# A change to a kernel

A Trainium2 kernel in raw Bass for eight cores. Each change is traced through the code before it is run; then its result is given, and at the end why.

## The inputs

From the reference program:

~~~python
kernel_name = 'mk_seq_postln_d1_jaxref_2048_bd54ba'
def setup_inputs(seed: int = 0):
    np.random.seed(seed)
    _w = jnp.asarray
    def _L0_attn_setup():
        import jax, jax.numpy as jnp
        import numpy as np
        B, T, D = (4, 2048, 2048)
        HS, NH, NG = (128, 16, 4)
        R = NH // NG
        key = jax.random.key(seed)
        ks = jax.random.split(key, 8)
        s = 0.02
        return {'x': jax.random.normal(ks[0], (B, T, D), dtype=jnp.float32), 'WQ': jax.random.normal(ks[1], (HS * NH, D), dtype=jnp.float32) * s, 'bQ': jax.random.normal(ks[2], (HS * NH,), dtype=jnp.float32) * s, 'WK': jax.random.normal(ks[3], (HS * NG, D), dtype=jnp.float32) * s, 'bK': jax.random.normal(ks[4], (HS * NG,), dtype=jnp.float32) * s, 'WV': jax.random.normal(ks[5], (HS * NG, D), dtype=jnp.float32) * s, 'bV': jax.random.normal(ks[6], (HS * NG,), dtype=jnp.float32) * s, 'proj': jax.random.normal(ks[7], (HS * NH, D), dtype=jnp.float32) * s}
    _L0_attn_in = _L0_attn_setup()
    def _L0_ffn_setup():
        import jax, jax.numpy as jnp
        import numpy as np
        HIDDEN = 2048
        INTER = 5632
        B, S = (2, 2048)
        def _ternary(key, shape):
            return jax.random.randint(key, shape, -1, 2).astype(jnp.float32)
        key = jax.random.key(seed)
        ks = jax.random.split(key, 7)
        x = jax.random.normal(ks[0], (B, S, HIDDEN), dtype=jnp.float32)
        gate_w = _ternary(ks[1], (INTER, HIDDEN))
        up_w = _ternary(ks[2], (INTER, HIDDEN))
        down_w = _ternary(ks[3], (HIDDEN, INTER))
        gate_s = jax.random.uniform(ks[4], (INTER,), minval=0.01, maxval=0.1, dtype=jnp.float32)
        up_s = jax.random.uniform(ks[5], (INTER,), minval=0.01, maxval=0.1, dtype=jnp.float32)
        down_s = jax.random.uniform(ks[6], (HIDDEN,), minval=0.01, maxval=0.1, dtype=jnp.float32)
        return {'x': x, 'gate_w': gate_w, 'up_w': up_w, 'down_w': down_w, 'gate_s': gate_s, 'up_s': up_s, 'down_s': down_s}
    _L0_ffn_in = _L0_ffn_setup()
    _d = {
        "L0_attn_x": _L0_attn_in["x"],
        "L0_attn_WQ": _L0_attn_in["WQ"],
        "L0_attn_bQ": _L0_attn_in["bQ"],
        "L0_attn_WK": _L0_attn_in["WK"],
        "L0_attn_bK": _L0_attn_in["bK"],
        "L0_attn_WV": _L0_attn_in["WV"],
        "L0_attn_bV": _L0_attn_in["bV"],
        "L0_attn_proj": _L0_attn_in["proj"],
        "L0_ffn_gate_w": _L0_ffn_in["gate_w"],
        "L0_ffn_up_w": _L0_ffn_in["up_w"],
        "L0_ffn_down_w": _L0_ffn_in["down_w"],
        "L0_ffn_gate_s": _L0_ffn_in["gate_s"],
        "L0_ffn_up_s": _L0_ffn_in["up_s"],
        "L0_ffn_down_s": _L0_ffn_in["down_s"],
    }
    _x0 = _d["L0_attn_x"]
    _d["L0_attn_x"] = jax.random.normal(jax.random.fold_in(jax.random.key(seed), 1), (2, 4096, 2048), dtype=_x0.dtype)
    del _x0
    return _d
~~~

## The kernel

This version passes the check below.

~~~python
import math
import numpy as np
import ml_dtypes
import concourse.bass as bass
import concourse.mybir as mybir
from concourse.bass_utils import run_bass_kernel_spmd
F32 = mybir.dt.float32
BF16 = mybir.dt.bfloat16
AF = mybir.ActivationFunctionType
OP = mybir.AluOpType
AX = mybir.AxisListType
D = 2048
CT = 16
DQ = 512
T = 4096
NQ = 1024
NT = 8
IT = 44
EPS = 1e-5
RSQ = math.sqrt(128.0)
NEG = -1.0e30
BASE = 16512
KB = 1024
class Prog:
    def __init__(self, nc):
        self.nc = nc
        self.sems = {}
        self.cnt = {}
        self.q = {"sync": [], "gpsimd": [], "scalar": [], "tensor": [], "vector": []}
        self.own = {"tensor": "pe", "vector": "ve", "scalar": "se", "gpsimd": "ge"}
    def sem(self, name):
        if name not in self.sems:
            self.sems[name] = self.nc.alloc_semaphore(name)
            self.cnt[name] = 0
        return name
    def op(self, eng, fn, waits=(), inc=True):
        name = self.sem(self.own[eng]) if inc else None
        self.q[eng].append((fn, [w for w in waits if w is not None], name, 1))
        if not inc:
            return None
        self.cnt[name] += 1
        return (name, self.cnt[name])
    def pe(self, fn, waits=(), inc=False):
        return self.op("tensor", fn, waits, inc)
    def ve(self, fn, waits=(), inc=True):
        return self.op("vector", fn, waits, inc)
    def se(self, fn, waits=(), inc=True):
        return self.op("scalar", fn, waits, inc)
    def dma(self, eng, fn, sem, waits=()):
        name = self.sem(sem)
        self.q[eng].append((fn, [w for w in waits if w is not None], name, 16))
        self.cnt[name] += 16
        return (name, self.cnt[name])
    def wait(self, eng, waits):
        self.q[eng].append((None, [w for w in waits if w is not None], None, 0))
    def emit(self):
        with self.nc.Block() as blk:
            for eng, items in self.q.items():
                def body(e, items=items):
                    seen = {}
                    for fn, waits, name, k in items:
                        for s, v in waits:
                            if seen.get(s, 0) < v:
                                e.wait_ge(self.sems[s], v)
                                seen[s] = v
                        if fn is not None:
                            ins = fn(e)
                            if name is not None:
                                ins.then_inc(self.sems[name], k)
                start = {"sync": blk.sync, "gpsimd": blk.gpsimd, "scalar": blk.scalar,
                                 "tensor": blk.tensor, "vector": blk.vector}[eng]
                start(body)
def build_program():
    nc = bass.Bass("TRN2", target_bir_lowering=False)
    def din(name, shape, dt=F32):
        return nc.dram_tensor(name, shape, dt, kind="ExternalInput").ap()
    xT = din("xT", [NT, 128, CT, 512])
    xq = din("xq", [NT, 128, D])
    wkd = din("wkd", [128, CT, DQ])
    wvd = din("wvd", [128, CT, DQ])
    wqd = din("wqd", [CT, 128, 4, DQ])
    prd = din("prd", [4, 4, 128, 4, 512])
    gud = din("gud", [IT, 128, 2, CT, 128])
    dnd = din("dnd", [4, 11, 128, 4, 512])
    bkd = din("bkd", [128, 4])
    bqd = din("bqd", [128, 4, 4])
    bqr = din("bqr", [4, DQ])
    bvr = din("bvr", [1, DQ])
    gsd = din("gsd", [128, IT])
    usd = din("usd", [128, IT])
    dsd = din("dsd", [1, D])
    mskd = din("mskd", [128, 512], BF16)
    idbd = din("idbd", [128, 128], BF16)
    outd = nc.dram_tensor("outd", [NQ, D], F32, kind="ExternalOutput").ap()
    x1fd = nc.dram_tensor("x1fd", [NQ, D], F32, kind="Internal").ap()
    out_r = outd.rearrange("(q p) o -> q p o", p=128)
    x1f_r = x1fd.rearrange("(q p) o -> q p o", p=128)
    x1f_c = x1fd.rearrange("(q p) o -> p q o", p=128)
    def sb(name, shape, dt, kb):
        return nc.alloc_sbuf_tensor_at(name, [128] + shape, dt, offset=BASE + int(kb * KB))
    KV = [80, 88, 96, 104, 112, 120, 24, 16]
    kT = [sb("kT%d" % j, [4, 512], BF16, KV[j]) for j in range(NT)]
    vv = [sb("vv%d" % j, [4, 512], BF16, KV[j] + 4) for j in range(NT)]
    wk = sb("wk", [CT, DQ], BF16, 0)
    wv = sb("wv", [CT, DQ], BF16, 64)
    wqs = sb("wqs", [CT, DQ], BF16, 152)
    xown = sb("xown", [CT, 512], BF16, 16)
    xown4 = [sb("xown4", [CT, 128], BF16, 192), sb("xown5", [CT, 128], BF16, 196)]
    xch = [sb("xch0", [CT, 512], BF16, 32), sb("xch1", [CT, 512], BF16, 48)]
    stg = [sb("stg%d" % i, [4, 512], F32, 168 + 8 * i) for i in range(3)]
    pjs = sb("pjs", [4, D], BF16, 128)
    qT = sb("qT", [4, NQ], BF16, 144)
    qn = sb("qn", [DQ], BF16, 205)
    LSC = [sb("lsc0", [4, 512], F32, 32), sb("lsc1", [3, 512], F32, 40)]
    LPP = [sb("lpp0", [4, 512], BF16, 184), sb("lpp1", [3, 512], BF16, 188)]
    LZN = sb("lzn", [512], BF16, 46)
    USC = sb("usc_", [8, 512], F32, 152)
    UPP = sb("upp", [8, 512], BF16, 184)
    UZN = sb("uzn", [512], BF16, 78)
    x1b = sb("x1b", [D], BF16, 74)
    y1 = [sb("y1%d" % i, [D], F32, kb) for i, kb in enumerate((168, 176, 152, 160))]
    pt = [sb("pt%d" % i, [4, 128], BF16, 192 + i) for i in range(4)]
    zT = [sb("zT%d" % i, [4, 128], BF16, 196 + i) for i in range(4)]
    x1T = [sb("x1T0", [CT, 512], BF16, 0), sb("x1T1", [CT, 512], BF16, 16)]
    gu = [sb("gu%d" % i, [2, CT, 128], BF16, 32 + 8 * i) for i in range(4)]
    hT = [sb("hT0", [IT, 512], BF16, 64), sb("hT1", [IT, 512], BF16, 108)]
    dT = [sb("dT%d" % i, [4, 512], BF16, 152 + 4 * i) for i in range(8)]
    sil = [sb("sil%d" % i, [512], F32, 200 + 2 * i) for i in range(2)]
    y2 = sb("y2", [NT, D], F32, 0)
    x1r = sb("x1r", [NT, 512], F32, 184)
    dsb = [sb("dsb0", [512], F32, 200), sb("dsb1", [512], F32, 202)]
    bvb = sb("bvb", [DQ], F32, 200)
    bqb = sb("bqb", [DQ], F32, 202)
    msk = sb("msk", [512], BF16, 204)
    o = 206.0
    def small(name, shape, dt=F32, size=4):
        nonlocal o
        t = sb(name, shape, dt, o)
        o += -(-math.prod(shape) * size // 32) * 32 / KB
        return t
    gsc = small("gsc", [IT])
    usc = small("usc", [IT])
    bkc = small("bkc", [4])
    bqc = small("bqc", [4])
    bq16 = small("bq16", [4, 4])
    idb = small("idb", [128], BF16, 2)
    mx = small("mx", [2, 8])
    nmx = small("nmx", [NT])
    sm = small("sm", [NT, 2])
    rec = small("rec", [NT])
    st = small("st", [2, 4, 6])
    mv = small("mv", [2, 2])
    ve_ = small("vpe", [2])
    lnv = small("lnv", [2])
    rstd = small("rstd", [2])
    st2 = sb("st2", [NT, 4, 6], F32, 204)
    mv2 = sb("mv2", [NT, 2], F32, 205)
    lv2 = sb("lv2", [NT, 3], F32, 205.25)
    assert o <= 207.8
    bank = [nc.alloc_psum_tensor("pb%d" % i, [128, 512], F32) for i in range(8)]
    bankb = [b[:].bitcast(BF16) for b in bank]
    P = Prog(nc)
    bf = [None] * 8
    t_wk, t_wv = [None] * CT, [None] * CT
    t_x = [[None] * CT for _ in range(NT)]
    def load_piece(dst, src, lo, hi, sem, table, waits=()):
        tk = P.dma("gpsimd", lambda e: e.dma_start(out=dst[:, lo:hi, :], in_=src[:, lo:hi, :]),
                   sem, waits)
        for ct in range(lo, hi):
            table[ct] = tk
    def load_x(j, waits):
        for p in range(4):
            load_piece(xch[j % 2], xT[j], 4 * p, 4 * p + 4, "x%d_%d" % (j % 2, p), t_x[j],
                       waits if p == 0 else ())
    cuts0 = [0, 1, 2, 4, 6, 8, 10, 12, 14, 16]
    for p, (lo, hi) in enumerate(zip(cuts0, cuts0[1:])):
        load_piece(wk, wkd, lo, hi, "wk%d" % p, t_wk)
        load_piece(xch[0], xT[0], lo, hi, "xa%d" % p, t_x[0])
        load_piece(wv, wvd, lo, hi, "wv%d" % p, t_wv)
    load_x(1, [t_x[0][12]])
    t_c = {}
    def const(nm, dst, src, waits=()):
        t_c[nm] = P.dma("sync", lambda e: e.dma_start(out=dst, in_=src), "c_" + nm, waits)
    const("bkc", bkc[:], bkd)
    const("bq16", bq16[:], bqd, [t_x[0][4]])
    for nm, dst, src in (("idb", idb[:], idbd), ("msk", msk[:], mskd), ("gsc", gsc[:], gsd),
                         ("usc", usc[:], usd), ("bvb", bvb[:], bvr.broadcast_to([128, DQ]))):
        const(nm, dst, src)
    const("bqr", stg[0][:], bqr.unsqueeze(0).broadcast_to([128, 4, DQ]), [t_x[1][15]])
    t_bqc = P.ve(lambda e: e.tensor_reduce(bqc[:], bq16[:], axis=AX.X, op=OP.add), [t_c["bq16"]])
    t_stg = [None, None, None]
    t_wq, t_pj = [None] * CT, [None] * 16
    fold_q = []
    def stage(src, table, i, dst, b, gate=None):
        tl = P.dma("sync", lambda e: e.dma_start(out=stg[b][:], in_=src), "stg%d" % b,
                   [t_stg[b], gate])
        fold_q.append((b, tl, table, i, dst))
    def fold():
        b, tl, table, i, dst = fold_q.pop(0)
        t1 = P.ve(lambda e: e.tensor_add(stg[b][:, 0:2, :], stg[b][:, 0:2, :], stg[b][:, 2:4, :]),
                  [tl])
        t_stg[b] = table[i] = P.ve(
            lambda e: e.tensor_add(dst, stg[b][:, 0, :], stg[b][:, 1, :]), [t1])
        return b
    n_wq = n_pj = 0
    def stage_wq(b, gate=None):
        nonlocal n_wq
        i = n_wq
        n_wq += 1
        stage(wqd[i], t_wq, i, wqs[:, i, :], b, gate)
    def stage_pj(b):
        nonlocal n_pj
        i = n_pj
        n_pj += 1
        g, c = i // 4, i % 4
        stage(prd[g, c], t_pj, i, pjs[:, g, c * 512:(c + 1) * 512], b)
    def folds_wq(n):
        for _ in range(n):
            b = fold()
            if n_wq < CT:
                stage_wq(b)
            else:
                stage_pj(b)
    def folds_pj(n):
        for _ in range(n):
            b = fold()
            if n_pj < 16 and not (b == 2 and n_pj >= 9):
                stage_pj(b)
    t_kT = [[None] * 4 for _ in range(NT)]
    t_vv = [None] * 32
    t_own = [None] * 6
    t_qT = [None] * NT
    t_kv = [None] * NT
    def evac_k(j, dq, bk, tm):
        t_kT[j][dq] = bf[bk] = P.se(lambda e: e.activation(
            out=kT[j][:, dq, :], in_=bank[bk][:], func=AF.Identity,
            bias=bkc[:, dq:dq + 1]), [tm, t_c["bkc"]])
    def evac_v(j, sv, bk, tm):
        t_vv[j * 4 + sv] = bf[bk] = P.ve(lambda e: e.tensor_add(
            vv[j][:, sv, :], bank[bk][:], bvb[:]), [tm, t_c["bvb"]])
    def mm_k(j, dq, ct, bk, waits, inc):
        return P.pe(lambda e: e.matmul(
            bank[bk][:], wk[:, ct, dq * 128:(dq + 1) * 128], xch[j % 2][:, ct, :],
            start=(ct == 0), stop=(ct == CT - 1)), waits, inc)
    def mm_v(j, sv, ct, bk, waits, inc):
        return P.pe(lambda e: e.matmul(
            bank[bk][:], xch[j % 2][:, ct, sv * 128:(sv + 1) * 128], wv[:, ct, :],
            start=(ct == 0), stop=(ct == CT - 1)), waits, inc)
    def k_group(j, dq, bk):
        for ct in range(CT):
            tm = mm_k(j, dq, ct, bk, [t_x[j][ct], bf[bk] if ct == 0 else None], ct == CT - 1)
        evac_k(j, dq, bk, tm)
    def v_group(j, sv, bk):
        for ct in range(CT):
            tm = mm_v(j, sv, ct, bk, [t_wv[ct], bf[bk] if ct == 0 else None], ct == CT - 1)
        evac_v(j, sv, bk, tm)
        t_kv[j] = tm
    def k_outer(j):
        for ct in range(CT):
            for dq in range(4):
                tm = mm_k(j, dq, ct, dq, [t_x[j][ct], bf[dq] if ct == 0 else None], ct == CT - 1)
                if ct == CT - 1:
                    evac_k(j, dq, dq, tm)
    def own_copy(j):
        dst = xown[:, :, j * 128:(j + 1) * 128] if j < 4 else xown4[j - 4][:]
        t_own[j] = P.ve(lambda e: e.tensor_copy(dst, xch[j % 2][:, :, 0:128]),
                        [t_x[j][ct] for ct in range(CT)])
    def kv_first():
        for ct in range(CT):
            last = ct == CT - 1
            for dq in range(4):
                tm = mm_k(0, dq, ct, dq, [t_wk[ct], t_x[0][ct]], last)
                if last:
                    evac_k(0, dq, dq, tm)
            for sv in range(4):
                tm = mm_v(0, sv, ct, 4 + sv, [t_wv[ct]], last)
                if last:
                    evac_v(0, sv, 4 + sv, tm)
        t_kv[0] = tm
        own_copy(0)
    def q_batch():
        for ct in range(CT):
            for dq in range(4):
                tm = P.pe(lambda e, ct=ct, dq=dq: e.matmul(
                    bank[dq][:], wqs[:, ct, dq * 128:(dq + 1) * 128], xown[:, ct, :],
                    start=(ct == 0), stop=(ct == CT - 1)),
                    [t_wq[ct], t_own[3], bf[dq]] if ct == 0 else [t_wq[ct]], ct == CT - 1)
                if ct == CT - 1:
                    t_qT[0] = bf[dq] = P.se(lambda e, dq=dq: e.activation(
                        out=qT[:, dq, 0:512], in_=bank[dq][:], func=AF.Identity,
                        bias=bqc[:, dq:dq + 1]), [tm, t_bqc])
        for i in range(1, 4):
            t_qT[i] = t_qT[0]
    t_qn = [None] * NT
    t_qn_free = None
    t_bqb = None
    def q_tile(i, bk):
        src = xown4[i - 4][:] if i < 6 else xch[i % 2][:, :, 0:128]
        for ct in range(CT):
            tm = P.pe(lambda e, ct=ct: e.matmul(
                bank[bk][:], src[:, ct, :], wqs[:, ct, :],
                start=(ct == 0), stop=(ct == CT - 1)),
                [bf[bk], t_wq[CT - 1], t_own[5]] if ct == 0 else (), ct == CT - 1)
        if i > 5:
            t_kv[i] = tm
        t_qn[i] = bf[bk] = P.ve(lambda e: e.tensor_add(qn[:], bank[bk][:], bqb[:]),
                                [tm, t_bqb, t_qn_free])
    def q_turn(i, bk):
        nonlocal t_qn_free
        for dq in range(4):
            tm = P.pe(lambda e, dq=dq: e.transpose(
                bankb[bk][:, dq * 128:(dq + 1) * 128], qn[:, dq * 128:(dq + 1) * 128],
                idb[:]), [bf[bk], t_qn[i], t_c["idb"]] if dq == 0 else (), dq == 3)
        t_qn_free = tm
        t_qT[i] = bf[bk] = P.se(lambda e: e.activation(
            out=qT[:, :, i * 128:(i + 1) * 128],
            in_=bankb[bk][:, 0:512].rearrange("p (d t) -> p d t", d=4), func=AF.Copy), [tm])
    kv_first()
    stage_wq(1, t_x[1][15])
    stage_wq(2)
    for j in range(1, 7):
        load_x(j + 1, [t_kv[j - 1], t_own[j - 1]])
        if j == 1:
            k_outer(j)
        else:
            for dq in range(4):
                k_group(j, dq, dq)
                if j == 6 and dq == 0:
                    q_turn(5, 6)
                    q_tile(4, 4)
                if j == 6 and dq == 1:
                    q_turn(4, 7)
        if j == 6:
            folds_pj(2)
        for sv in range(4):
            v_group(j, sv, 4 + sv)
        if j <= 5:
            own_copy(j)
        if j == 1:
            t = P.ve(lambda e: e.tensor_add(stg[0][:, 0:2, :], stg[0][:, 0:2, :], stg[0][:, 2:4, :]),
                     [t_c["bqr"]])
            t_bqb = t_stg[0] = P.ve(
                lambda e: e.tensor_add(bqb[:], stg[0][:, 0, :], stg[0][:, 1, :]), [t])
            stage_wq(0)
        if j < 5:
            folds_wq([0, 3, 4, 4, 5][j])
        if j == 5:
            folds_pj(3)
            q_batch()
            q_tile(5, 5)
            folds_pj(3)
        if j == 6:
            folds_pj(2)
    order = [3, 2, 1, 0, 7, 6, 5, 4]
    place = {i: m for m, i in enumerate(order)}
    S_BANKS, T_BANKS, Z_BANK = [2, 3], [4, 5, 7], 6
    ns = nt = npt = 0
    t_sc = {}
    t_pp = {}
    t_zn_free = None
    t_pt = [None] * 4
    t_zT = [None] * 4
    t_zTr = [None] * NT
    t_exp = [None] * NT
    t_nm = [None] * NT
    t_z = [None] * NT
    t_zn = [None] * NT
    t_x1b = [None] * NT
    t_xb_free = None
    t_st1 = [None] * NT
    t_xq = [None] * NT
    t_x1T = [None] * NT
    t_stat = [None] * NT
    t_rec = [None] * NT
    t_norm = [None] * NT
    t_n = [None] * NT
    def sc_of(i):
        return (USC, "u") if i > 3 else (LSC[(3 - i) % 2], (3 - i) % 2)
    def pp_of(i):
        return (UPP, "u") if i > 3 else (LPP[(3 - i) % 2], (3 - i) % 2)
    buf1 = [0, 1, 0, 1, 0, 1, 2, 3]
    def load_xq(m):
        i, b = order[m], buf1[m]
        w = [t_st1[order[m - 2]], t_x1b[order[m - 2]]] if 2 <= m < 6 else ([t_stg[b]] if m < 2 else [t_exp[4][-1]])
        t_xq[i] = P.dma("sync", lambda e: e.dma_start(out=y1[b][:], in_=xq[i]), "xq%d" % b,
                        [t for t in w if t is not None])
    def scores(i):
        nonlocal ns
        b = place[i] % 2
        buf, key = sc_of(i)
        for c in range(i, -1, -1):
            bk = S_BANKS[ns % 2]
            ns += 1
            for dq in range(4):
                tm = P.pe(lambda e, c=c, dq=dq, bk=bk: e.matmul(
                    bank[bk][:], qT[:, dq, i * 128:(i + 1) * 128], kT[c][:, dq, :],
                    start=(dq == 0), stop=(dq == 3 and c < i)),
                    [bf[bk], t_qT[i], t_kT[c][3]] if dq == 0 else (), dq == 3 and c < i)
            if c == i:
                tm = P.pe(lambda e, bk=bk: e.matmul(
                    bank[bk][:], idb[:], msk[:], start=False, stop=True), [t_c["msk"], t_c["idb"]], True)
            tv = bf[bk] = P.ve(lambda e, c=c, bk=bk: e.tensor_scalar(
                out=buf[:, i - c, :], in0=bank[bk][:], scalar1=1.0, scalar2=None,
                op0=OP.mult, op1=OP.max, accum_out=mx[:, b, c:c + 1]), [tm, t_sc.get(key)])
        tn = P.ve(lambda e: e.tensor_reduce(
            nmx[:, i:i + 1], mx[:, b, 0:i + 1], axis=AX.X, op=OP.max, negate=True), [tv])
        t_nm[i] = tn
    def softmax(i):
        buf, key = sc_of(i)
        pb, pkey = pp_of(i)
        tn = t_nm[i]
        n = i + 1
        cuts = [(0, (n + 1) // 2, 0), ((n + 1) // 2, n, 1)] if n > 2 else [(0, n, 0)]
        te = []
        for lo, hi, h in cuts:
            te.append(P.se(lambda e, lo=lo, hi=hi, h=h: e.activation(
                out=pb[:, lo:hi, :], in_=buf[:, lo:hi, :], func=AF.Exp,
                bias=nmx[:, i:i + 1], scale=1.0, accum_out=sm[:, i, h:h + 1]), [tn, t_pp.get(pkey)]))
        t_sc[key] = te[-1]
        t_exp[i] = [te[0] if p < cuts[0][1] else te[-1] for p in range(n)]
    def turn_p(i, c):
        nonlocal nt, npt
        pb, pkey = pp_of(i)
        bk = T_BANKS[nt % 3]
        nt += 1
        r = npt % 4
        npt += 1
        for j in range(4):
            tm = P.pe(lambda e, j=j: e.transpose(
                bankb[bk][:, j * 128:(j + 1) * 128], pb[:, i - c, j * 128:(j + 1) * 128], idb[:]),
                [bf[bk], t_exp[i][i - c]] if j == 0 else (), j == 3)
        t_pp[pkey] = tm
        tv = bf[bk] = P.se(lambda e: e.activation(
            out=pt[r][:].rearrange("p j t -> p (j t)"), in_=bankb[bk][:, 0:512], func=AF.Copy),
            [tm, t_pt[r]])
        return r, tv
    def values(i, hooks=None):
        hooks = hooks or {}
        cs = list(range(i, -1, -1))
        ready = {}
        for m in range(len(cs) + 2):
            if m < len(cs):
                ready[m] = turn_p(i, cs[m])
            if m >= 2:
                c = cs[m - 2]
                r, tv = ready[m - 2]
                for j in range(4):
                    first, last = m == 2 and j == 0, m == len(cs) + 1 and j == 3
                    tm = P.pe(lambda e, c=c, r=r, j=j, first=first, last=last: e.matmul(
                        bank[Z_BANK][:], pt[r][:, j, :], vv[c][:, j, :],
                        start=first, stop=last),
                        [tv, t_vv[c * 4 + 3], bf[Z_BANK] if first else None] if j == 0 else (), j == 3)
                t_pt[r] = tm
            if m in hooks:
                hooks[m]()
        t_z[i] = tm
        zn = UZN if i > 3 else LZN
        t_zn[i] = bf[Z_BANK] = P.ve(lambda e: e.tensor_copy(zn[:], bank[Z_BANK][:]),
                                    [tm, t_zn_free])
    def turn_z(i):
        nonlocal nt, t_zn_free
        zn = UZN if i > 3 else LZN
        bk = T_BANKS[nt % 3]
        nt += 1
        for d in range(4):
            tm = P.pe(lambda e, d=d: e.transpose(
                bankb[bk][:, d * 128:(d + 1) * 128], zn[:, d * 128:(d + 1) * 128], idb[:]),
                [bf[bk], t_zn[i]] if d == 0 else (), d == 3)
        t_zn_free = tm
        t_zTr[i] = bf[bk] = P.ve(lambda e: e.tensor_copy(
            zT[i % 4][:].rearrange("p d t -> p (d t)"), bankb[bk][:, 0:512]), [tm, t_zT[i % 4]])
    def reciprocal(i):
        if i > 1:
            t1 = P.ve(lambda e: e.tensor_scalar(
                out=rec[:, i:i + 1], in0=sm[:, i, 0:1], scalar1=sm[:, i, 1:2], scalar2=RSQ,
                op0=OP.add, op1=OP.mult), [t_exp[i][-1]])
        else:
            t1 = P.ve(lambda e: e.tensor_scalar(
                out=rec[:, i:i + 1], in0=sm[:, i, 0:1], scalar1=RSQ, scalar2=None,
                op0=OP.mult), [t_exp[i][-1]])
        t_rec[i] = P.ve(lambda e: e.reciprocal(rec[:, i:i + 1], rec[:, i:i + 1]), [t1])
    def project(i, c, pb):
        b, h = buf1[place[i]], place[i] % 2
        if c == 0:
            reciprocal(i)
        for d in range(4):
            tm = P.pe(lambda e, d=d: e.matmul(
                bank[pb][:], zT[i % 4][:, d, :], pjs[:, d, c * 512:(c + 1) * 512],
                start=(d == 0), stop=(d == 3)),
                [bf[pb], t_zTr[i], t_pj[15]] if d == 0 else (), d == 3)
        ty = bf[pb] = P.ve(lambda e: e.scalar_tensor_tensor(
            out=y1[b][:, c * 512:(c + 1) * 512], in0=bank[pb][:], scalar=rec[:, i:i + 1],
            in1=y1[b][:, c * 512:(c + 1) * 512], op0=OP.mult, op1=OP.add),
            [tm, t_rec[i], t_xq[i]])
        ts = P.ve(lambda e: e.bn_stats(out=st[:, h, c, :], in_=y1[b][:, c * 512:(c + 1) * 512]),
                  [ty])
        t_zT[i % 4] = tm
        if c == 3:
            t1 = P.ve(lambda e: e.bn_aggr(out=mv[:, h, :], in_=st[:, h].rearrange("p a s -> p (a s)")),
                      [ts])
            t_stat[i] = P.ve(lambda e: e.tensor_scalar(
                out=ve_[:, h:h + 1], in0=mv[:, h, 1:2], scalar1=float(EPS), scalar2=None, op0=OP.add),
                [t1])
    def norm_a(i):
        b, h = buf1[place[i]], place[i] % 2
        t1 = P.se(lambda e: e.activation(out=lnv[:, h:h + 1], in_=ve_[:, h:h + 1], func=AF.Ln), [t_stat[i]])
        t1 = P.se(lambda e: e.activation(out=rstd[:, h:h + 1], in_=lnv[:, h:h + 1], func=AF.Exp,
                                         scale=-0.5), [t1])
        t_n[i] = P.ve(lambda e: e.tensor_scalar(
            out=y1[b][:], in0=y1[b][:], scalar1=mv[:, h, 0:1], scalar2=rstd[:, h:h + 1],
            op0=OP.subtract, op1=OP.mult), [t1])
        t_st1[i] = P.dma("sync", lambda e: e.dma_start(out=x1f_r[i], in_=y1[b][:]), "x1f%d" % b, [t_n[i]])
    def norm_b(i):
        m, b = place[i], buf1[place[i]]
        t_x1b[i] = P.se(lambda e: e.activation(out=x1b[:], in_=y1[b][:], func=AF.Copy),
                        [t_n[i], t_xb_free])
        if m + 2 < 6:
            load_xq(m + 2)
    def turn_x1(i):
        nonlocal nt, t_xb_free
        for h in range(2):
            bk = T_BANKS[nt % 3]
            nt += 1
            for d in range(8):
                tm = P.pe(lambda e, d=d, h=h, bk=bk: e.transpose(
                    bankb[bk][:, d * 128:(d + 1) * 128],
                    x1b[:, (h * 8 + d) * 128:(h * 8 + d + 1) * 128], idb[:]),
                    [bf[bk], t_x1b[i]] if d == 0 else (), d == 7)
            src = bankb[bk].rearrange("p (d t) -> p d t", d=8)
            dst = x1T[i // 4][:, h * 8:h * 8 + 8, (i % 4) * 128:(i % 4 + 1) * 128]
            if h == 0:
                ta = bf[bk] = P.se(lambda e, dst=dst, src=src: e.activation(
                    out=dst, in_=src, func=AF.Copy), [tm])
            else:
                tb = bf[bk] = P.ve(lambda e, dst=dst, src=src: e.tensor_copy(dst, src), [tm])
        t_xb_free = tm
        t_x1T[i] = [ta, tb]
    t_gu = [[None, None] for _ in range(IT)]
    t_gu_free = [None] * 4
    gu_at = {}
    ngu = 0
    t_sil = [None] * 2
    t_h = [[None, None] for _ in range(IT)]
    nu = 0
    def load_gu(it, waits=()):
        nonlocal ngu
        s = ngu % 4
        ngu += 1
        gu_at[it] = (s, P.dma("gpsimd", lambda e: e.dma_start(out=gu[s][:], in_=gud[it]),
                              "gu%d" % s, list(waits) + [t_gu_free[s]]))
    def half(it, tch, w, bk, more=()):
        s, tg = gu_at[it]
        xw = [t for i in range(4 * tch, 4 * tch + 4) for t in t_x1T[i]]
        for ct in range(CT):
            tm = P.pe(lambda e, ct=ct: e.matmul(
                bank[bk][:], gu[s][:, w, ct, :], x1T[tch][:, ct, :],
                start=(ct == 0), stop=(ct == CT - 1)),
                [tg, bf[bk]] + xw if ct == 0 else (), ct == CT - 1)
        t_gu_free[s] = tm
        return tm
    def unit(it, tch, gb, ub, more=(), between=()):
        nonlocal nu
        s = nu % 2
        nu += 1
        tm = half(it, tch, 0, gb)
        ta = bf[gb] = P.se(lambda e: e.activation(
            out=sil[s][:], in_=bank[gb][:], func=AF.Silu, scale=gsc[:, it:it + 1]),
            [tm, t_sil[s], t_c["gsc"], *more])
        for fn in between:
            fn()
        tm = half(it, tch, 1, ub)
        t_h[it][tch] = bf[ub] = t_sil[s] = P.ve(lambda e: e.scalar_tensor_tensor(
            out=hT[tch][:, it, :], in0=bank[ub][:], scalar=usc[:, it:it + 1],
            in1=sil[s][:], op0=OP.mult, op1=OP.mult), [tm, ta, t_c["usc"], *more])
    q_tile(6, 1)
    k_group(7, 0, 0)
    q_turn(6, 5)
    scores(3)
    softmax(3)
    folds_pj(2)
    k_group(7, 1, 1)
    k_group(7, 2, 0)
    values(3)
    scores(2)
    softmax(2)
    folds_pj(1)
    turn_z(3)
    k_group(7, 3, 1)
    q_tile(7, 0)
    values(2)
    scores(1)
    softmax(1)
    folds_pj(1)
    turn_z(2)
    q_turn(7, 5)
    v_group(7, 0, 1)
    values(1)
    scores(0)
    softmax(0)
    folds_pj(1)
    turn_z(1)
    v_group(7, 1, 0)
    folds_pj(1)
    v_group(7, 2, 1)
    load_xq(0)
    load_xq(1)
    values(0)
    v_group(7, 3, 0)
    turn_z(0)
    FIRST = 6
    for it in range(4):
        load_gu(it, [t_z[0], t_zn_free, t_kv[7]] if it == 0 else ())
    u_more = [t_vv[31], t_qn[7]]
    def part(i, c, pb):
        return lambda: project(i, c, pb)
    prev = None
    for i, lo in ((7, 3), (6, 2), (5, 1), (4, 0)):
        scores(i)
        if prev is not None:
            turn_x1(lo + 1)
        softmax(i)
        if prev is not None:
            turn_z(prev)
        project(lo, 0, 0)
        project(lo, 1, 1)
        values(i, {1: part(lo, 2, 0), 2: part(lo, 3, 1), i - 1: lambda lo=lo: norm_a(lo),
                   i + 1: lambda lo=lo: norm_b(lo)})
        prev = i
    load_xq(6)
    load_xq(7)
    project(7, 0, 0)
    project(7, 1, 1)
    turn_x1(0)
    project(7, 2, 7)
    project(7, 3, 6)
    turn_z(4)
    unit(0, 0, 0, 1, u_more, [lambda: norm_a(7)])
    norm_b(7)
    load_gu(4)
    project(6, 0, 7)
    project(6, 1, 6)
    unit(1, 0, 0, 1, u_more, [part(6, 2, 7), part(6, 3, 6), lambda: turn_x1(7), lambda: norm_a(6)])
    norm_b(6)
    load_gu(5)
    project(5, 0, 7)
    project(5, 1, 6)
    unit(2, 0, 0, 1, u_more, [part(5, 2, 7), part(5, 3, 6), lambda: turn_x1(6), lambda: norm_a(5)])
    norm_b(5)
    project(4, 0, 7)
    project(4, 1, 6)
    unit(3, 0, 0, 1, u_more, [part(4, 2, 7), part(4, 3, 6), lambda: turn_x1(5), lambda: norm_a(4)])
    norm_b(4)
    unit(4, 0, 0, 1, u_more)
    turn_x1(4)
    unit(5, 0, 0, 1, u_more)
    att_end = [w for i in range(NT) for w in t_x1T[i]] + [t_st1[i] for i in (7, 6, 5, 4)]
    ring = [0, 1, 2, 3, 4, 5, 6, 7]
    nr = 0
    seq = [(2, 1), (3, 1), (4, 1), (5, 1)]
    again = [0, 1]
    for it in range(FIRST, IT):
        seq += [(it, 1), (it, 0)]
        if it in (12, 20):
            seq.append(((it - 12) // 8, 1))
    loads = [s[0] for n, s in enumerate(seq) if n >= 4 and s[1] == 1]
    t_dT = [None] * 44
    t_dT_free = [None] * 44
    def load_dT(s, waits):
        t_dT[s] = P.dma("gpsimd", lambda e: e.dma_start(out=dT[s % 8][:], in_=dnd[s // 11, s % 11]),
                        "dT%d" % (s % 8), waits)
    left = {}
    for it, h in seq:
        left[it] = left.get(it, 0) + 1
    for n, (it, h) in enumerate(seq):
        unit(it, h, ring[nr % 8], ring[(nr + 1) % 8], att_end if n == 0 else ())
        nr += 2
        left[it] -= 1
        if left[it] == 0 and loads:
            load_gu(loads.pop(0))
        if (it, h) == (16, 0):
            for s in range(8):
                load_dT(s, att_end)
    t_ds = [None] * 4
    t_add = [None] * NT
    t_x1r = None
    t_out = []
    gate_end = [t_h[IT - 1][0], t_h[IT - 1][1]]
    def down(ch):
        nonlocal t_x1r
        t_ds[ch] = P.dma("sync", lambda e, ch=ch: e.dma_start(
            out=dsb[ch % 2][:], in_=dsd[:, ch * 512:(ch + 1) * 512].broadcast_to([128, 512])),
            "ds%d" % (ch % 2), [t_add[NT - 1]] if ch >= 2 else gate_end)
        t_x1r = P.dma("sync", lambda e, ch=ch: e.dma_start(
            out=x1r[:], in_=x1f_c[:, :, ch * 512:(ch + 1) * 512]), "x1r",
            [t_st1[i] for i in range(NT)] + (gate_end if ch == 0 else [t_add[NT - 1]]))
        def mm(tt, it, waits, inc):
            s = ch * 11 + it // 4
            return P.pe(lambda e: e.matmul(
                bank[tt][:], hT[tt // 4][:, it, (tt % 4) * 128:(tt % 4 + 1) * 128], dT[s % 8][:, it % 4, :],
                start=(it == 0), stop=(it == IT - 1)), waits, inc)
        cut = 40 if ch < 3 else 12
        tm = None
        for it in range(cut):
            s = ch * 11 + it // 4
            for tt in range(NT):
                hw = t_h[IT - 5] if it == 0 else (t_h[IT - 1] if it == IT - 4 else [])
                tm = mm(tt, it, [t_dT[s], bf[tt] if it == 0 else None, *hw], it % 4 == 3 and tt == NT - 1)
            if it % 4 == 3:
                t_dT_free[s] = tm
                if s + 8 < 44:
                    load_dT(s + 8, [tm])
        t_st = [None] * NT
        for tt in range(NT):
            for it in range(cut, IT):
                s = ch * 11 + it // 4
                hw = t_h[IT - 1] if it == IT - 4 else []
                tm = mm(tt, it, [t_dT[s], *hw] if it % 4 == 0 else (), it == IT - 1)
            t_st[tt] = bf[tt] = P.ve(lambda e, tt=tt: e.scalar_tensor_tensor(
                out=y2[:, tt, ch * 512:(ch + 1) * 512], in0=bank[tt][:], scalar=1.0,
                in1=dsb[ch % 2][:], op0=OP.mult, op1=OP.mult), [tm, t_ds[ch], *(gate_end if ch == 0 else ())])
            if ch == 3:
                ta = P.ve(lambda e, tt=tt: e.tensor_add(
                    y2[:, tt, ch * 512:(ch + 1) * 512], y2[:, tt, ch * 512:(ch + 1) * 512],
                    x1r[:, tt, :]), [t_st[tt], t_x1r])
                tb = P.ve(lambda e, tt=tt: e.bn_stats(
                    out=st2[:, tt, ch, :], in_=y2[:, tt, ch * 512:(ch + 1) * 512]), [ta])
                t1 = P.ve(lambda e, tt=tt: e.bn_aggr(
                    out=mv2[:, tt, :], in_=st2[:, tt].rearrange("p a s -> p (a s)")), [tb])
                t1 = P.ve(lambda e, tt=tt: e.tensor_scalar(
                    out=lv2[:, tt, 0:1], in0=mv2[:, tt, 1:2], scalar1=float(EPS), scalar2=None,
                    op0=OP.add), [t1])
                t1 = P.se(lambda e, tt=tt: e.activation(
                    out=lv2[:, tt, 1:2], in_=lv2[:, tt, 0:1], func=AF.Ln), [t1])
                t1 = P.se(lambda e, tt=tt: e.activation(
                    out=lv2[:, tt, 2:3], in_=lv2[:, tt, 1:2], func=AF.Exp, scale=-0.5), [t1])
                npart = 4 if tt == NT - 1 else 1
                w = D // npart
                for q in range(npart):
                    tn = P.ve(lambda e, tt=tt, q=q, w=w: e.tensor_scalar(
                        out=y2[:, tt, q * w:(q + 1) * w], in0=y2[:, tt, q * w:(q + 1) * w],
                        scalar1=mv2[:, tt, 0:1], scalar2=lv2[:, tt, 2:3],
                        op0=OP.subtract, op1=OP.mult), [t1])
                    t_out.append(P.dma("sync", lambda e, tt=tt, q=q, w=w: e.dma_start(
                        out=out_r[tt][:, q * w:(q + 1) * w], in_=y2[:, tt, q * w:(q + 1) * w]),
                        "out", [tn]))
        s0 = ch * 11 + cut // 4
        for s in range(s0, ch * 11 + 11):
            t_dT_free[s] = tm
            if s + 8 < 44:
                load_dT(s + 8, [tm])
        if ch < 3:
            for tt in range(NT):
                t_add[tt] = P.ve(lambda e, tt=tt: e.tensor_add(
                    y2[:, tt, ch * 512:(ch + 1) * 512], y2[:, tt, ch * 512:(ch + 1) * 512],
                    x1r[:, tt, :]), [t_st[tt], t_x1r])
                P.ve(lambda e, tt=tt: e.bn_stats(
                    out=st2[:, tt, ch, :], in_=y2[:, tt, ch * 512:(ch + 1) * 512]), [t_add[tt]])
    for ch in range(4):
        down(ch)
    P.wait("sync", [t_out[-1]])
    P.emit()
    return nc
def rows(c):
    b, cc = c // 4, c % 4
    return b, (np.arange(NT)[:, None] * 512 + cc * 128 + np.arange(128)[None, :]).reshape(-1)
def kernel(L0_attn_x, L0_attn_WQ, L0_attn_bQ, L0_attn_WK, L0_attn_bK,
           L0_attn_WV, L0_attn_bV, L0_attn_proj, L0_ffn_gate_w, L0_ffn_up_w,
           L0_ffn_down_w, L0_ffn_gate_s, L0_ffn_up_s, L0_ffn_down_s):
    f32 = np.float32
    def arr(a):
        return np.asarray(a, f32)
    def con(a):
        return np.ascontiguousarray(a)
    x = arr(L0_attn_x)
    WQ, WK, WV, proj = arr(L0_attn_WQ), arr(L0_attn_WK), arr(L0_attn_WV), arr(L0_attn_proj)
    wkd = con(WK.reshape(DQ, CT, 128).transpose(2, 1, 0))
    wvd = con(WV.reshape(DQ, CT, 128).transpose(2, 1, 0))
    wqd = con(WQ.reshape(4, DQ, CT, 128).transpose(2, 3, 0, 1))
    prd = con(proj.reshape(4, 4, 128, 4, 512).transpose(1, 3, 2, 0, 4))
    g4 = arr(L0_ffn_gate_w).reshape(IT, 128, CT, 128).transpose(0, 3, 2, 1)
    u4 = arr(L0_ffn_up_w).reshape(IT, 128, CT, 128).transpose(0, 3, 2, 1)
    gud = con(np.stack([g4, u4], axis=2))
    dnd = con(arr(L0_ffn_down_w).reshape(4, 512, 11, 4, 128).transpose(0, 2, 4, 3, 1))
    bQ = arr(L0_attn_bQ)
    shared = dict(
        wkd=wkd, wvd=wvd, wqd=wqd, prd=prd, gud=gud, dnd=dnd,
        bkd=con(arr(L0_attn_bK).reshape(4, 128).T),
        bqd=con(bQ.reshape(4, 4, 128).transpose(2, 1, 0)),
        bqr=con(bQ.reshape(4, DQ)),
        bvr=con(arr(L0_attn_bV).reshape(1, DQ)),
        gsd=con(arr(L0_ffn_gate_s).reshape(IT, 128).T),
        usd=con(arr(L0_ffn_up_s).reshape(IT, 128).T),
        dsd=con(arr(L0_ffn_down_s).reshape(1, D)),
        idbd=np.eye(128, dtype=f32).astype(ml_dtypes.bfloat16))
    in_maps = []
    for c in range(8):
        b, own = rows(c)
        cc = c % 4
        tiles = [cc] + [t for t in range(4) if t != cc]
        xb = x[b].reshape(NT, 4, 128, D)[:, tiles].reshape(NT, 512, CT, 128)
        xTc = con(xb.transpose(0, 3, 2, 1))
        s = np.concatenate([t * 128 + np.arange(128) for t in tiles])
        t = cc * 128 + np.arange(128)
        m = np.where(s[None, :] > t[:, None], f32(NEG), f32(0.0)).astype(ml_dtypes.bfloat16)
        in_maps.append(dict(shared, xT=xTc, xq=con(x[b][own].reshape(NT, 128, D)), mskd=con(m)))
    nc = build_program()
    res = run_bass_kernel_spmd(nc, in_maps, core_ids=list(range(8)))
    outp = np.empty((2, T, D), dtype=f32)
    for c in range(8):
        b, own = rows(c)
        outp[b, own] = np.asarray(res.results[c]["outd"], dtype=f32)
    return outp
~~~

## The check

Each version is built for the chip and then run in the instruction-level simulator with its race detector on. The run must end, and the outputs must be finite and agree with the reference within bounds. A version can fail by a data race, a semaphore race, a deadlock, NaN or inf, wrong values, a read of memory that it has not written, or a refusal by the build. The simulator fills memory that was never written with NaN and refuses most reads of bytes that still belong to an earlier tile.

## Change 1, to the kernel above

~~~diff
--- before.py
+++ after.py
@@ -16,6 +16,7 @@
 NQ = 1024
 NT = 8
 IT = 44
+HI = 6
 EPS = 1e-5
 RSQ = math.sqrt(128.0)
 NEG = -1.0e30
@@ -77,6 +78,7 @@
     xT = din("xT", [NT, 128, CT, 512])
     xq = din("xq", [NT, 128, D])
     wkd = din("wkd", [128, CT, DQ])
+    wknd = din("wknd", [128, 4, D])
     wvd = din("wvd", [128, CT, DQ])
     wqd = din("wqd", [CT, 128, 4, DQ])
     prd = din("prd", [4, 4, 128, 4, 512])
@@ -98,9 +100,10 @@
     x1f_c = x1fd.rearrange("(q p) o -> p q o", p=128)
     def sb(name, shape, dt, kb):
         return nc.alloc_sbuf_tensor_at(name, [128] + shape, dt, offset=BASE + int(kb * KB))
-    KV = [80, 88, 96, 104, 112, 120, 24, 16]
-    kT = [sb("kT%d" % j, [4, 512], BF16, KV[j]) for j in range(NT)]
-    vv = [sb("vv%d" % j, [4, 512], BF16, KV[j] + 4) for j in range(NT)]
+    kT = [sb("kT%d" % j, [4, 512], BF16, 80 + 8 * j) for j in range(HI)]
+    vv = [sb("vv%d" % j, [4, 512], BF16, kb) for j, kb in enumerate((84, 92, 100, 108, 116, 124, 16, 20))]
+    wkn = sb("wkn", [4, D], BF16, 0)
+    qw = sb("qw", [CT, 256], BF16, 24)
     wk = sb("wk", [CT, DQ], BF16, 0)
     wv = sb("wv", [CT, DQ], BF16, 64)
     wqs = sb("wqs", [CT, DQ], BF16, 152)
@@ -111,9 +114,9 @@
     pjs = sb("pjs", [4, D], BF16, 128)
     qT = sb("qT", [4, NQ], BF16, 144)
     qn = sb("qn", [DQ], BF16, 205)
-    LSC = [sb("lsc0", [4, 512], F32, 32), sb("lsc1", [3, 512], F32, 40)]
+    LSC = sb("lsc", [4, 512], F32, 24)
     LPP = [sb("lpp0", [4, 512], BF16, 184), sb("lpp1", [3, 512], BF16, 188)]
-    LZN = sb("lzn", [512], BF16, 46)
+    LZN = sb("lzn", [512], BF16, 191)
     USC = sb("usc_", [8, 512], F32, 152)
     UPP = sb("upp", [8, 512], BF16, 184)
     UZN = sb("uzn", [512], BF16, 78)
@@ -141,6 +144,8 @@
     gsc = small("gsc", [IT])
     usc = small("usc", [IT])
     bkc = small("bkc", [4])
+    bkh = small("bkh", [4, 2], BF16, 2)
+    qb = small("qb", [2])
     bqc = small("bqc", [4])
     bq16 = small("bq16", [4, 4])
     idb = small("idb", [128], BF16, 2)
@@ -212,7 +217,7 @@
         nonlocal n_pj
         i = n_pj
         n_pj += 1
-        g, c = i // 4, i % 4
+        g, c = i % 4, i // 4
         stage(prd[g, c], t_pj, i, pjs[:, g, c * 512:(c + 1) * 512], b)
     def folds_wq(n):
         for _ in range(n):
@@ -224,7 +229,7 @@
     def folds_pj(n):
         for _ in range(n):
             b = fold()
-            if n_pj < 16 and not (b == 2 and n_pj >= 9):
+            if n_pj < 16 and not (b == 2 and n_pj >= 6):
                 stage_pj(b)
     t_kT = [[None] * 4 for _ in range(NT)]
     t_vv = [None] * 32
@@ -252,7 +257,7 @@
         evac_k(j, dq, bk, tm)
     def v_group(j, sv, bk):
         for ct in range(CT):
-            tm = mm_v(j, sv, ct, bk, [t_wv[ct], bf[bk] if ct == 0 else None], ct == CT - 1)
+            tm = mm_v(j, sv, ct, bk, [t_wv[ct], t_x[j][ct], bf[bk] if ct == 0 else None], ct == CT - 1)
         evac_v(j, sv, bk, tm)
         t_kv[j] = tm
     def k_outer(j):
@@ -318,24 +323,18 @@
     kv_first()
     stage_wq(1, t_x[1][15])
     stage_wq(2)
-    for j in range(1, 7):
+    t_wkn = None
+    for j in range(1, HI):
         load_x(j + 1, [t_kv[j - 1], t_own[j - 1]])
         if j == 1:
             k_outer(j)
         else:
             for dq in range(4):
                 k_group(j, dq, dq)
-                if j == 6 and dq == 0:
-                    q_turn(5, 6)
-                    q_tile(4, 4)
-                if j == 6 and dq == 1:
-                    q_turn(4, 7)
-        if j == 6:
-            folds_pj(2)
+        tk = t_kT[j][3]
         for sv in range(4):
             v_group(j, sv, 4 + sv)
-        if j <= 5:
-            own_copy(j)
+        own_copy(j)
         if j == 1:
             t = P.ve(lambda e: e.tensor_add(stg[0][:, 0:2, :], stg[0][:, 0:2, :], stg[0][:, 2:4, :]),
                      [t_c["bqr"]])
@@ -345,12 +344,14 @@
         if j < 5:
             folds_wq([0, 3, 4, 4, 5][j])
         if j == 5:
+            load_x(7, [t_kv[5], t_own[5]])
+            t_wkn = [P.dma("gpsimd", lambda e, h=h: e.dma_start(
+                out=wkn[:, 2 * h:2 * h + 2, :], in_=wknd[:, 2 * h:2 * h + 2, :]), "wkn%d" % h, [tk])
+                for h in range(2)]
             folds_pj(3)
             q_batch()
             q_tile(5, 5)
             folds_pj(3)
-        if j == 6:
-            folds_pj(2)
     order = [3, 2, 1, 0, 7, 6, 5, 4]
     place = {i: m for m, i in enumerate(order)}
     S_BANKS, T_BANKS, Z_BANK = [2, 3], [4, 5, 7], 6
@@ -363,6 +364,40 @@
     t_zTr = [None] * NT
     t_exp = [None] * NT
     t_nm = [None] * NT
+    t_last_sc = [None] * NT
+    t_qw = t_qb = None
+    t_qw2 = []
+    def query_keys():
+        nonlocal t_qw, t_qb
+        t1 = P.ve(lambda e: e.tensor_copy(bkh[:, :, 0], bkc[:]), [t_c["bkc"]])
+        t_bkh = P.ve(lambda e: e.tensor_sub(bkh[:, :, 1], bkc[:], bkh[:, :, 0]), [t1])
+        for h in range(8):
+            bk = h % 2
+            for d in (2 * h, 2 * h + 1):
+                for g in range(4):
+                    tm = P.pe(lambda e, d=d, g=g, bk=bk: e.matmul(
+                        bank[bk][:, (d % 2) * 256:(d % 2 + 1) * 256],
+                        wkn[:, g, d * 128:(d + 1) * 128], qT[:, g, HI * 128:NQ],
+                        start=(g == 0), stop=(g == 3)),
+                        [bf[bk], *t_wkn, t_qT[6], t_qT[7]] if d % 2 == 0 and g == 0 else (),
+                        d % 2 == 1 and g == 3)
+            dst = qw[:, 2 * h:2 * h + 2, :].rearrange("p d t -> p (d t)")
+            if h % 2 == 0:
+                t_a = bf[bk] = P.se(lambda e, dst=dst, bk=bk: e.activation(
+                    out=dst, in_=bank[bk][:], func=AF.Copy), [tm, t_sc["l"]])
+            else:
+                t_b = bf[bk] = P.ve(lambda e, dst=dst, bk=bk: e.tensor_copy(dst, bank[bk][:]),
+                                    [tm, t_sc["l"]])
+        for i in (6, 7):
+            for g in range(4):
+                tm = P.pe(lambda e, i=i, g=g: e.matmul(
+                    bank[7][:, 2 * (i - HI):2 * (i - HI) + 2], qT[:, g, i * 128:(i + 1) * 128],
+                    bkh[:, g, :], start=(g == 0), stop=(g == 3)),
+                    [bf[7], t_bkh] if i == 6 and g == 0 else (), i == 7 and g == 3)
+        t_qb = bf[7] = P.ve(lambda e: e.tensor_reduce(
+            qb[:], bank[7][:, 0:4].rearrange("p (i h) -> p i h", i=2), axis=AX.X, op=OP.add), [tm])
+        t_qw = t_a
+        t_qw2.append(t_b)
     t_z = [None] * NT
     t_zn = [None] * NT
     t_x1b = [None] * NT
@@ -375,7 +410,7 @@
     t_norm = [None] * NT
     t_n = [None] * NT
     def sc_of(i):
-        return (USC, "u") if i > 3 else (LSC[(3 - i) % 2], (3 - i) % 2)
+        return (USC, "u") if i > 3 else (LSC, "l")
     def pp_of(i):
         return (UPP, "u") if i > 3 else (LPP[(3 - i) % 2], (3 - i) % 2)
     buf1 = [0, 1, 0, 1, 0, 1, 2, 3]
@@ -391,20 +426,30 @@
         for c in range(i, -1, -1):
             bk = S_BANKS[ns % 2]
             ns += 1
-            for dq in range(4):
-                tm = P.pe(lambda e, c=c, dq=dq, bk=bk: e.matmul(
-                    bank[bk][:], qT[:, dq, i * 128:(i + 1) * 128], kT[c][:, dq, :],
-                    start=(dq == 0), stop=(dq == 3 and c < i)),
-                    [bf[bk], t_qT[i], t_kT[c][3]] if dq == 0 else (), dq == 3 and c < i)
+            if c < HI:
+                for dq in range(4):
+                    tm = P.pe(lambda e, c=c, dq=dq, bk=bk: e.matmul(
+                        bank[bk][:], qT[:, dq, i * 128:(i + 1) * 128], kT[c][:, dq, :],
+                        start=(dq == 0), stop=(dq == 3 and c < i)),
+                        [bf[bk], t_qT[i], t_kT[c][3]] if dq == 0 else (), dq == 3 and c < i)
+            else:
+                for ct in range(CT):
+                    tm = P.pe(lambda e, c=c, ct=ct, bk=bk: e.matmul(
+                        bank[bk][:], qw[:, ct, (i - HI) * 128:(i - HI + 1) * 128], xch[c % 2][:, ct, :],
+                        start=(ct == 0), stop=(ct == CT - 1 and c < i)),
+                        [bf[bk], t_qw, *t_qw2, t_x[c][15]] if ct == 0 else (), ct == CT - 1 and c < i)
             if c == i:
                 tm = P.pe(lambda e, bk=bk: e.matmul(
                     bank[bk][:], idb[:], msk[:], start=False, stop=True), [t_c["msk"], t_c["idb"]], True)
             tv = bf[bk] = P.ve(lambda e, c=c, bk=bk: e.tensor_scalar(
-                out=buf[:, i - c, :], in0=bank[bk][:], scalar1=1.0, scalar2=None,
-                op0=OP.mult, op1=OP.max, accum_out=mx[:, b, c:c + 1]), [tm, t_sc.get(key)])
+                out=buf[:, i - c, :], in0=bank[bk][:],
+                scalar1=qb[:, i - HI:i - HI + 1] if c >= HI else 0.0, scalar2=None,
+                op0=OP.add, op1=OP.max, accum_out=mx[:, b, c:c + 1]),
+                [tm, t_sc.get(key), t_qb if c >= HI else None])
         tn = P.ve(lambda e: e.tensor_reduce(
             nmx[:, i:i + 1], mx[:, b, 0:i + 1], axis=AX.X, op=OP.max, negate=True), [tv])
         t_nm[i] = tn
+        t_last_sc[i] = tm
     def softmax(i):
         buf, key = sc_of(i)
         pb, pkey = pp_of(i)
@@ -487,7 +532,7 @@
             tm = P.pe(lambda e, d=d: e.matmul(
                 bank[pb][:], zT[i % 4][:, d, :], pjs[:, d, c * 512:(c + 1) * 512],
                 start=(d == 0), stop=(d == 3)),
-                [bf[pb], t_zTr[i], t_pj[15]] if d == 0 else (), d == 3)
+                [bf[pb], t_zTr[i], t_pj[4 * c + 3]] if d == 0 else (), d == 3)
         ty = bf[pb] = P.ve(lambda e: e.scalar_tensor_tensor(
             out=y1[b][:, c * 512:(c + 1) * 512], in0=bank[pb][:], scalar=rec[:, i:i + 1],
             in1=y1[b][:, c * 512:(c + 1) * 512], op0=OP.mult, op1=OP.add),
@@ -572,50 +617,59 @@
         t_h[it][tch] = bf[ub] = t_sil[s] = P.ve(lambda e: e.scalar_tensor_tensor(
             out=hT[tch][:, it, :], in0=bank[ub][:], scalar=usc[:, it:it + 1],
             in1=sil[s][:], op0=OP.mult, op1=OP.mult), [tm, ta, t_c["usc"], *more])
-    q_tile(6, 1)
-    k_group(7, 0, 0)
-    q_turn(6, 5)
+    v_group(6, 0, 0)
+    q_turn(5, 5)
     scores(3)
     softmax(3)
-    folds_pj(2)
-    k_group(7, 1, 1)
-    k_group(7, 2, 0)
+    q_tile(4, 1)
+    folds_pj(1)
+    v_group(6, 1, 0)
     values(3)
     scores(2)
     softmax(2)
+    q_turn(4, 5)
     folds_pj(1)
+    v_group(6, 2, 1)
     turn_z(3)
-    k_group(7, 3, 1)
-    q_tile(7, 0)
+    v_group(6, 3, 0)
+    folds_pj(1)
     values(2)
     scores(1)
     softmax(1)
+    q_tile(6, 1)
     folds_pj(1)
     turn_z(2)
-    q_turn(7, 5)
-    v_group(7, 0, 1)
+    v_group(7, 0, 0)
+    folds_pj(1)
+    q_turn(6, 5)
     values(1)
+    q_tile(7, 1)
+    folds_pj(1)
     scores(0)
     softmax(0)
-    folds_pj(1)
     turn_z(1)
     v_group(7, 1, 0)
     folds_pj(1)
+    q_turn(7, 5)
     v_group(7, 2, 1)
+    folds_pj(1)
+    values(0)
+    v_group(7, 3, 0)
+    folds_pj(2)
     load_xq(0)
     load_xq(1)
-    values(0)
-    v_group(7, 3, 0)
     turn_z(0)
+    query_keys()
     FIRST = 6
-    for it in range(4):
-        load_gu(it, [t_z[0], t_zn_free, t_kv[7]] if it == 0 else ())
     u_more = [t_vv[31], t_qn[7]]
     def part(i, c, pb):
         return lambda: project(i, c, pb)
     prev = None
     for i, lo in ((7, 3), (6, 2), (5, 1), (4, 0)):
         scores(i)
+        if i == 6:
+            for it in range(4):
+                load_gu(it, [t_last_sc[6]] if it == 0 else ())
         if prev is not None:
             turn_x1(lo + 1)
         softmax(i)
@@ -775,6 +829,7 @@
     WQ, WK, WV, proj = arr(L0_attn_WQ), arr(L0_attn_WK), arr(L0_attn_WV), arr(L0_attn_proj)
     wkd = con(WK.reshape(DQ, CT, 128).transpose(2, 1, 0))
     wvd = con(WV.reshape(DQ, CT, 128).transpose(2, 1, 0))
+    wknd = con(WK.reshape(4, 128, D).transpose(1, 0, 2))
     wqd = con(WQ.reshape(4, DQ, CT, 128).transpose(2, 3, 0, 1))
     prd = con(proj.reshape(4, 4, 128, 4, 512).transpose(1, 3, 2, 0, 4))
     g4 = arr(L0_ffn_gate_w).reshape(IT, 128, CT, 128).transpose(0, 3, 2, 1)
@@ -783,7 +838,7 @@
     dnd = con(arr(L0_ffn_down_w).reshape(4, 512, 11, 4, 128).transpose(0, 2, 4, 3, 1))
     bQ = arr(L0_attn_bQ)
     shared = dict(
-        wkd=wkd, wvd=wvd, wqd=wqd, prd=prd, gud=gud, dnd=dnd,
+        wkd=wkd, wknd=wknd, wvd=wvd, wqd=wqd, prd=prd, gud=gud, dnd=dnd,
         bkd=con(arr(L0_attn_bK).reshape(4, 128).T),
         bqd=con(bQ.reshape(4, 4, 128).transpose(2, 1, 0)),
         bqr=con(bQ.reshape(4, DQ)),
~~~

### Trace

1. The diff, in order.
 - `HI = 6`, and a new input `wknd` [128,4,D].
 - SBUF: kT6 and kT7 are gone; vv6 is at 16 and vv7 at 20. `wkn` is 0-16 (over wk), `qw` 24-32, one `LSC` 24-32, `LZN` 191-192. New smalls are `bkh` and `qb`.
 - `stage_pj` swaps g and c; `folds_pj` retires buffer 2 at `n_pj >= 6`; `v_group` waits `t_x`.
 - The j loop ends at 5 and adds `load_x(7)` and the wkn loads.
 - `query_keys` uses banks 0, 1 and 7. `scores` has a path for c>=6, and its tensor_scalar becomes an add.
 - `project` waits `t_pj[4*c+3]`; the middle schedule is rewritten; gu loads gate on `t_last_sc[6]`.
 - The host adds `wknd`.

2. Small space, in bytes from 206 KB: gsc 192, usc 192, bkc, bkh, qb and bqc 32 each (512 so far), bq16 64, idb 256, mx 64, nmx 32, sm 64, rec 32 (1024), st 192, then mv, ve_, lnv and rstd 128. The total is 1344, so o = 207.3125, under the assert's 207.8.

3. Staging. Does every fold find a queue entry, and is stg2 (184-192) dead before LPP0, LPP1 and LZN use it? wq items start on buffers 1, 2, 0. The 16 wq folds (3+4+4+5) leave pj0, pj1, pj2 on buffers 2, 0, 1.
 - First `folds_pj(3)` at j=5: stages pj3 (b2), pj4 (b0), pj5 (b1), so n_pj=6.
 - Second `folds_pj(3)`: folding pj3 has b==2 and 6>=6, so nothing is staged; pj4 and pj5 then stage pj6 (b0) and pj7 (b1).
 - Left: pj6 to pj15, ten folds. The schedule has eight calls of 1 and one of 2, which is ten. Two are always queued until the end.
 - Softmax(3) writes LPP0 after `t_nm[3]`, a VectorE count later than pj3's fold. LPP1 spans 188-191 and LZN starts at 191, so they do not overlap.

4. Projection layout: `g, c = i % 4, i // 4` reads `prd[g, c]` and writes `pjs[:, g, c*512...]`. Chunk c holds pieces 4c to 4c+3, and `t_pj[4*c+3]` is the latest of them on the same engine. `load_xq(0)` and `load_xq(1)` follow all ten folds, so `t_stg[0]` is pj14's fold and `t_stg[1]` pj15's. y1[0] and y1[1] do not cut into staging.

5. wkn over wk: at j=5, `tk = t_kT[j][3]` is the evacuation of the last K group, and no mm_k follows. That ScalarE op waited on the final matmul. The Trainium skill's TensorE page states that MATMULs complete in program order, so earlier wk reads are finished. The two loads have separate semaphores, and the DMA casts on gpsimd, where casts are allowed.

6. x chunks: `load_x(6)` waits t_kv[4] and t_own[4]; `load_x(7)` waits t_kv[5] and t_own[5], both assigned just before. The x1 semaphores reach 64 at j=7, and no later load runs beside an unfinished wait. K groups no longer wait for x6 and x7; who does? `v_group` now carries `t_x[j][ct]`. q_tile(6) reads xch0 with no x wait, yet v_group(6,0..3) precede it on TensorE. q_tile(7) follows v_group(7,0,0). Both closed.

7. Region 16-32: xown's last reader is q_batch. vv6's first write waits on a later TensorE matmul, and so does LSC's first write in scores(3). LSC holds 4×512 fp32 = 8 KB, so it ends at 32. With one buffer, scores(2) waits `t_sc["l"]` from softmax(3), already recorded; the same holds for scores(1) and scores(0). `qw` is 16×256×2 = 8 KB over it, and both evacuations wait `t_sc["l"]` of softmax(0). No overlap with vv7 (20-24).

8. xown4 (192-196) and xown5 (196-200) against pt and zT: q_tile(4,1) is emitted before values(3), whose transposes gate the first pt write. q_tile(5,5) is earlier still. qn alternates tile 5, turn 5, tile 4, turn 4, tile 6, turn 6, tile 7, turn 7, and `t_qn_free` guards each rewrite.

9. Banks: v groups and q tiles use 0 and 1, scores 2 and 3, q_turn bank 5, which is shared with T_BANKS. Each first writer waits `bf[bk]`, and each reader updates it. In `query_keys`, h=0 waits the v_group(7,3) evacuation, h=2 waits h=0's ScalarE copy, and h=7 uses bank 1 after h=5. The bank-7 products wait `bf[7]`, and their reduction resets it. No wait points to an instruction emitted later, on any queue, so no cycle appears.

10. Accumulation bits: d even and d odd share a bank in columns 0-255 and 256-511. Does the second start damage the first? The Trainium skill's PSUM page says a first matmul clears bits over the bank but keeps data. The first group has ended by then. The same holds for bank 7, columns 0-1 then 2-3.

11. Mathematics: `wknd` is [p,g,d] = WK[g*128+p, d]. With qT[:, g, 768:1024] as moving operand, the output is (WK^T q)[d, t], 128 partitions by 256. `dst` flattens d pairs in the same order as the bank. Scores then contract qw[:, ct] with xch[:, ct], giving q·WKx. The missing q·bk comes from bkh: column 0 the bf16 value, column 1 the residual; bkc's layout [p,g] matches. The reduce over h gives qb[128,2]. Tile i=6 takes column 0 and i=7 column 1. A bf16 qw rounds about as coarsely as the former bf16 kT, so no new scale of error enters.

12. Operands: tensor_scalar reads one PSUM tensor plus a [P,1] fp32 SBUF scalar. `scalar2=None` with op1 max and accum_out is the form used before; op0 becomes add with 0.0, equal to the old multiply by 1.0, or with qb. For i=7: c=7 takes 16 matmuls without increment, then the mask matmul with stop and increment; c=6 increments at ct=15; c=5 uses kT5. `t_kT[6]`, which stays None, is never indexed for an operand.

13. qw visibility: h even ends at h=6 on ScalarE (`t_qw`), h odd at h=7 on VectorE (`t_qw2`). Scores wait both, and both engines are strict FIFO. `t_bkh` gates the bias product, `t_qb` the add. VectorE's residual op waits `t1`, so the same-engine read-after-write is covered.

14. Late overlays: gu0-3 (32-64) load after `t_last_sc[6]`, the incremented last matmul of scores(6), which follows both xch readers; the later three loads sit behind that wait on gpsimd. The dropped `t_z[0]` and `t_zn_free` guarded LSC and LZN at 32-47, which no longer live there. x1T0 over wkn is first written by turn_x1(3), after query_keys on TensorE. x1T1 over vv6, vv7 and qw is first written in unit(1), after values(7), values(6) and both scores. UPP over LZN: softmax(7) waits `t_nm[7]`, which depends on scores matmuls placed after turn_z(0).

15. No fault was found. The riskiest new access is scores' read of xch0 and xch1 long after the V groups, against the gu loads; `load_gu(it, [t_last_sc[6]] if it == 0 else ())` closes it. Next is qw over LSC, closed by `t_sc["l"]`. The forecast is a pass; what remains is numeric margin and builder details.

Verdict before the run: it passes the check (chance of passing: 90 in 100).

### Result

The version passed the check. It also gave the right result on a Trainium2 chip.

## Why change 1 passed

A near version failed with a data race:

~~~text
RaceCondition: Single-core race (core 0)
READ(xch0_65) without proper synchronization with prior op WRITE(xch0_65) that updates x0_0 to 48, but this READ only waited on x0_0 >= 32. The prior op is SDMA packets on SWDGE queue 0 (qPoolDynamic) engines 0,1,2,3,4,5,6,7,8,9,10,11,12,13,14,15 (#47 on engine 0).
Prior Instruction I-346 :  PL DMACopy out=[dt.bfloat16@xch0_65_set:[[8192, 128], [1, 2048]]] in=[dt.float32@xT_set+6291456:[[8192, 128], [1, 2048]]] queue=qPoolDynamic mode=Copy oob_is_err=True cce_op=AluOpType.bypass single_packet=False ant_dge_precooked=False  update:S[x0_0]+=16
[cut]
~~~

From that version to this one:

~~~diff
--- before.py
+++ after.py
@@ -258,5 +258,5 @@
     def v_group(j, sv, bk):
         for ct in range(CT):
-            tm = mm_v(j, sv, ct, bk, [t_wv[ct], bf[bk] if ct == 0 else None], ct == CT - 1)
+            tm = mm_v(j, sv, ct, bk, [t_wv[ct], t_x[j][ct], bf[bk] if ct == 0 else None], ct == CT - 1)
         evac_v(j, sv, bk, tm)
         t_kv[j] = tm
~~~

The easiest break is the first read of x chunks 6 and 7. In the old kernel `k_group(6, ...)` and `k_group(7, ...)` ran ahead of the V groups on TensorE and waited `t_x[j][ct]`. `v_group` waited only for `wv` and the bank. Change 1 removes those K groups, so `v_group(6,0,0)` becomes the first reader of chunk 6. The added `t_x[j][ct]` in its wait list carries the order.

The near version lacks exactly that term. Its message fits: `x0_0` counts 16, 32 and 48 for chunks 2, 4 and 6. The source offset 6291456 is 6 × 1048576, so the unordered write is piece 0 of chunk 6. The wait for 32 is the one left by chunk 4's K groups. The reader is not named; likely it is the first matmul of `v_group(6,0,0)`.

`q_tile(6,1)`, `q_tile(7,1)` and the new score matmuls over `xch` come later on the same queue. The score matmuls also wait `t_x[c][15]`.

The deciding rule is in the message: a read needs proper synchronization with the write, such as a wait for the value the write brings. The Trainium skill's DMA page agrees that data has landed only at the full increment. A chip run of the near version: not run.

The trace in hindsight. The forecast was right, and step 6 decided it: it asks who waits for x6 and x7 and closes on `v_group now carries t_x[j][ct]`. Step 15 ranks the gu loads as riskiest instead.

Step 9, "v groups and q tiles use 0 and 1", holds only for the rewritten schedule: `q_tile(5, 5)` uses bank 5 and the loop's V groups use banks 4 to 7. Their `bf` waits still hold. Step 12, "`t_kT[6]`, which stays None": it is a list of four None, and the conclusion stands.

The pass, with the right result on the chip, settles step 15's doubt about numeric margin and builder details.

To carry over. When a change removes the first consumer of a DMA-filled buffer, find the next reader on that queue and check that it waits for this load's semaphore value, since it may have relied on the removed consumer's wait.
